# Channel mix moved ahead of the projection for tiles 8–15, with a reworked PSUM layout, transpose source, output path and tail

A Trainium2 kernel in raw Bass, reviewed for correctness before it was run.

## The reference

~~~python
import numpy as np
import jax
import jax.numpy as jnp
def _softmax(x, axis=-1):
    return jax.nn.softmax(x, axis=axis)
def _gelu(x):
    return jax.nn.gelu(x, approximate=True)
def _silu(x):
    return jax.nn.silu(x)
def _sigmoid(x):
    return jax.nn.sigmoid(x)
def _layernorm(x, axis=-1, eps=1e-05):
    m = jnp.mean(x, axis=axis, keepdims=True)
    v = jnp.var(x, axis=axis, keepdims=True)
    return (x - m) / jnp.sqrt(v + eps)
def _scatter_add(tgt, idx, src, axis=0):
    return tgt.at[idx].add(src)
def _segment_sum(src, seg, n):
    return jax.ops.segment_sum(src, seg, n)
kernel_name = 'mk_cond_resid_d2_seqx_r8_f5f0dd'
def setup_inputs(seed: int=0):
    np.random.seed(seed)
    _w = jnp.asarray
    def _rec_inputs():
        import jax
        import jax.numpy as jnp
        _rk = jax.random.key(seed)
        x = -7.109e-05 + 0.9999 * jax.random.normal(jax.random.fold_in(_rk, 1), (64, 32, 512), jnp.float32)
        _lenS = 32 - jax.random.randint(jax.random.fold_in(_rk, 7), (64,), 0, max(1, 32 // 4) + 1, jnp.int32)
        _lenS2 = 32 - jax.random.randint(jax.random.fold_in(_rk, 8), (64,), 0, max(1, 32 // 4) + 1, jnp.int32)
        itok_B_0_15 = jax.random.randint(jax.random.fold_in(_rk, 11), (64,), 0, 16, jnp.int32)
        itok_B_0_2 = jax.random.randint(jax.random.fold_in(_rk, 12), (64,), 0, 3, jnp.int32)
        return (x, itok_B_0_15, itok_B_0_2)
    x, itok_B_0_15, itok_B_0_2 = _rec_inputs()
    def _L0_cond_setup():
        import jax, jax.numpy as jnp
        import numpy as np
        NUM_CONDITIONS = 16
        IN_CH = 32
        OUT_CH = 32
        B = 64
        T = 512
        key = jax.random.key(seed)
        k_x, k_w, k_c = jax.random.split(key, 3)
        x = jax.random.normal(k_x, (B, IN_CH, T), dtype=jnp.float32)
        bound = float(np.sqrt(6.0 / IN_CH))
        weights = jax.random.uniform(k_w, (NUM_CONDITIONS, IN_CH, OUT_CH), dtype=jnp.float32, minval=-bound, maxval=bound)
        condition = jax.random.randint(k_c, (B,), 0, NUM_CONDITIONS, dtype=jnp.int64)
        return {'x': x, 'weights': weights, 'condition': condition}
    _L0_cond_all = _L0_cond_setup()
    _L0_cond_in = {k: v for k, v in _L0_cond_all.items() if k in ('weights',)}
    del _L0_cond_all
    def _L1_cond_setup():
        import jax, jax.numpy as jnp
        import numpy as np
        B, S, D_IN, D_OUT = (4, 256, 512, 512)
        R, NUM_LABELERS = (32, 5)
        LORA_SCALING = 16 / 32
        key = jax.random.key(seed)
        k1, k2, k3, k4, k5 = jax.random.split(key, 5)
        x = jax.random.normal(k1, (B, S, D_IN), dtype=jnp.float32)
        labeler_index = jax.random.randint(k2, (B,), 0, NUM_LABELERS, dtype=jnp.int64)
        W = jax.random.normal(k3, (D_OUT, D_IN), dtype=jnp.float32) * 0.02
        lora_A = jax.random.normal(k4, (NUM_LABELERS, D_IN, R), dtype=jnp.float32) * 0.02
        lora_B_w = jax.random.normal(k5, (D_OUT, R), dtype=jnp.float32) * 0.02
        return {'x': x, 'labeler_index': labeler_index, 'W': W, 'lora_A': lora_A, 'lora_B_w': lora_B_w}
    _L1_cond_all = _L1_cond_setup()
    _L1_cond_in = {k: v for k, v in _L1_cond_all.items() if k in ('W', 'lora_A', 'lora_B_w')}
    del _L1_cond_all
    return {'x': x, 'itok_B_0_15': itok_B_0_15, 'itok_B_0_2': itok_B_0_2, 'L0_cond_weights': _L0_cond_in['weights'], 'L1_cond_W': _L1_cond_in['W'], 'L1_cond_lora_A': _L1_cond_in['lora_A'], 'L1_cond_lora_B_w': _L1_cond_in['lora_B_w']}
def reference(x, itok_B_0_15, itok_B_0_2, L0_cond_weights, L1_cond_W, L1_cond_lora_A, L1_cond_lora_B_w):
    import jax
    import jax.numpy as jnp
    def _L0_cond_ref(x, weights, condition):
        import jax, jax.numpy as jnp
        import numpy as np
        NUM_CONDITIONS = 16
        IN_CH = 32
        OUT_CH = 32
        B = 64
        T = 512
        W = weights[condition]
        return jnp.einsum('bct,bcd->bdt', x, W)
    def _L1_cond_ref(x, labeler_index, W, lora_A, lora_B_w):
        import jax, jax.numpy as jnp
        import numpy as np
        B, S, D_IN, D_OUT = (4, 256, 512, 512)
        R, NUM_LABELERS = (32, 5)
        LORA_SCALING = 16 / 32
        base = jnp.einsum('bsi,oi->bso', x, W)
        labelers_A = lora_A[labeler_index]
        low = jnp.einsum('bsi,bir->bsr', x, labelers_A)
        delta = jnp.einsum('bsr,or->bso', low, lora_B_w) * LORA_SCALING
        return base + delta
    x = x + _L0_cond_ref(x, L0_cond_weights, itok_B_0_15)
    x = x + _L1_cond_ref(x, itok_B_0_2, L1_cond_W, L1_cond_lora_A, L1_cond_lora_B_w)
    return x
_drawn_inputs = setup_inputs
def setup_inputs(seed=0):
    import zlib
    import numpy as np
    out = dict(_drawn_inputs(seed))
    spreads = {}
    factors = {}
    for name, (base, spread) in spreads.items():
        noise = np.random.default_rng([zlib.crc32(name.encode()), seed]).standard_normal(out[name].shape)
        drawn = base * np.exp(spread * noise) if base else spread * noise
        out[name] = jnp.asarray(drawn.astype(out[name].dtype))
    for name, factor in factors.items():
        out[name] = (out[name] * factor).astype(out[name].dtype)
    return out
~~~

## The kernel before

This version passed the check below.

~~~python
from contextlib import ExitStack
import concourse.bass as bass
from concourse import mybir
F32 = mybir.dt.float32
F32R = mybir.dt.float32r
I32 = mybir.dt.int32
ALU = mybir.AluOpType
COPY = mybir.ActivationFunctionType.Copy
P = 128
def conditioned_lora_kernel(nc, x, cond, label, W0, W, A, Bw, out):
    B, S, T = x.shape
    NL, _, R = A.shape
    O = W.shape[0]
    BT = P // S
    TILES = B // BT
    PAIRS = TILES // 2
    QUADS = TILES // 4
    QS = 4 * BT
    HS = QS // 2
    GROUPS = ((0, 1), (2, 3), (4, 5, 6, 7), (8, 9, 10, 11), (12, 13, 14, 15))
    C = T // P
    OC = O // P
    Q = P // R
    WARM = 6
    H = O // 2
    E = O // 4
    W_ORDER = (1, 0, 3, 2)
    assert S == R == 32 and T == O == 512
    J = T // Q
    assert J == P and C == J // R and C == Q and OC == Q
    x_pair = x.rearrange("(k b) s (q j) -> k q s b j", b=2 * BT, q=Q)
    x_tile = x.rearrange("(k b) s t -> k (b s) t", b=BT)
    A_cols = A.rearrange("l (p c) r -> p l (c r)", c=C)
    Bw_cols = Bw.rearrange("(p o) r -> p (o r)", o=OC)
    out_rows = out.rearrange("(k b) s t -> k s b t", b=BT)
    W0_rows = W0.rearrange("n c d -> (n c) d")
    with ExitStack() as ctx:
        def sb(name, shape, dt=F32):
            return ctx.enter_context(nc.sbuf_tensor(name, shape, dt))
        def ps(name, shape):
            return ctx.enter_context(nc.psum_tensor(name, shape, F32))
        def sem(name):
            return ctx.enter_context(nc.semaphore(name))
        warm = sb("warm", [P, P], F32R)
        ident = sb("ident", [P, P])
        fold_id = sb("fold_id", [P, R])
        p_num = sb("p_num", [P, 1])
        group = sb("group", [P, 1])
        row_of = sb("row_of", [P, 1])
        cond_i = sb("cond_i", [1, B], I32)
        label_i = sb("label_i", [1, B], I32)
        a_at = sb("a_at", [1, B], I32)
        cond_r = sb("cond_r", [1, B], F32R)
        ones_r = sb("ones_r", [1, P], F32R)
        cond_all = sb("cond_all", [P, B])
        w0_row = sb("w0_row", [P, TILES], I32)
        w_sb = sb("w_sb", [P, OC, T])
        a_sb = sb("a_sb", [P, NL * C * R])
        a_sel = sb("a_sel", [P, B, C * R])
        bw_sb = sb("bw_sb", [P, OC, R])
        bw_rep = sb("bw_rep", [P, OC, Q, R])
        b_stack = sb("b_stack", [P, O], F32R)
        m_hi = sb("m_hi", [P, C, O], F32R)
        m_lo = sb("m_lo", [P, C, O], F32R)
        w0_sel = sb("w0_sel", [P, TILES, S])
        x_rows = sb("x_rows", [P, 2, T])
        x_sb = sb("x_sb", [P, 2, 2, BT, J])
        xt = sb("xt", [P, 2, 2, C, P])
        xt_hi = sb("xt_hi", [P, 2, C, 2 * P], F32R)
        xt_lo = sb("xt_lo", [P, 2, C, 2 * P], F32R)
        mix = sb("mix", [P, 4, S])
        u_sb = sb("u_sb", [P, 4, O])
        low_rep = sb("low_rep", [P, 4, Q, R])
        low_stack = sb("low_stack", [P, 4 * P], F32R)
        y_sb = sb("y_sb", [P, QUADS - 1, BT, O])
        y_two = sb("y_two", [P, BT, H])
        y_one = sb("y_one", [P, 2, BT, E])
        p_y = [ps(f"p_y{i}", [P, O]) for i in range(4)]
        p_u = [ps(f"p_u{i}", [P, O]) for i in range(2)]
        p_low = ps("p_low", [P, O])
        p_fold = ps("p_fold", [P, O])
        p_end = [p_u[0], p_u[1], p_low, p_fold]
        s_cond_in = sem("s_cond_in")
        s_label_in = sem("s_label_in")
        s_bw_in = sem("s_bw_in")
        s_a_in = sem("s_a_in")
        s_w_in = [sem(f"s_w_in{i}") for i in range(OC)]
        s_rows_in = [sem(f"s_rows_in{i}") for i in range(2)]
        s_x_in = [sem(f"s_x_in{i}") for i in range(2)]
        s_w0_in = [sem(f"s_w0_in{i}") for i in range(QUADS)]
        s_y_out = sem("s_y_out")
        s_warm = sem("s_warm")
        s_pool = sem("s_pool")
        s_group = sem("s_group")
        s_ones = sem("s_ones")
        s_cond = sem("s_cond")
        s_cond_all = sem("s_cond_all")
        s_cond_sb = sem("s_cond_sb")
        s_row_of = sem("s_row_of")
        s_w0_row = sem("s_w0_row")
        s_a_at = sem("s_a_at")
        s_a_pool = sem("s_a_pool")
        s_a_act = sem("s_a_act")
        s_diag = sem("s_diag")
        s_diag_right = sem("s_diag_right")
        s_bw_rep = sem("s_bw_rep")
        s_bT = sem("s_bT")
        s_bhi = sem("s_bhi")
        s_blo = sem("s_blo")
        s_m = sem("s_m")
        s_mhi = sem("s_mhi")
        s_mlo = sem("s_mlo")
        s_rows_t = sem("s_rows_t")
        s_rows_xt = sem("s_rows_xt")
        s_xt = sem("s_xt")
        s_xhi = sem("s_xhi")
        s_xlo = sem("s_xlo")
        s_low = sem("s_low")
        s_low_rep = sem("s_low_rep")
        s_fold = sem("s_fold")
        s_stack = sem("s_stack")
        s_stack_lo = sem("s_stack_lo")
        s_u = sem("s_u")
        s_u_even = sem("s_u_even")
        s_u_odd = sem("s_u_odd")
        s_mix = sem("s_mix")
        s_y = sem("s_y")
        s_y_copied = sem("s_y_copied")
        s_two = sem("s_two")
        s_one = sem("s_one")
        s_end_act = sem("s_end_act")
        s_end_dve = sem("s_end_dve")
        left, right = slice(0, H), slice(H, O)
        halves = (left, right)
        blk = ctx.enter_context(nc.Block())
        @blk.sync
        def _(sp):
            def load(p, slot):
                for q in range(Q):
                    sp.dma_start(x_sb[R * q:R * (q + 1), slot].rearrange("s u b j -> s (u b) j"),
                                 x_pair[p, q]).then_inc(s_x_in[slot], 16)
            def store(k):
                sp.wait_ge(s_y_copied, BT * (k + 1))
                for j in range(4):
                    sp.dma_start(out_rows[4 * k + j], y_sb[S * j:S * (j + 1), k]).then_inc(s_y_out, 16)
            def load_next(p):
                sp.wait_ge(s_xt, 2 * (p - 2))
                load(p, p % 2)
            sp.dma_start(x_rows[:, 0], x_tile[0]).then_inc(s_rows_in[0], 16)
            for o in W_ORDER:
                sp.dma_start(w_sb[:, o], W[P * o:P * (o + 1), :]).then_inc(s_w_in[o], 16)
            sp.dma_start(x_rows[:, 1], x_tile[1]).then_inc(s_rows_in[1], 16)
            sp.dma_start(a_sb[:].rearrange("p (l n) -> p l n", l=NL), A_cols).then_inc(s_a_in, 16)
            load(1, 1)
            load(2, 0)
            load_next(3)
            load_next(4)
            load_next(5)
            store(0)
            load_next(6)
            load_next(7)
            store(1)
            store(2)
            sp.wait_ge(s_two, BT)
            for j in range(4):
                sp.dma_start(out_rows[TILES - 4 + j // 2][:, :, halves[j % 2]],
                             y_two[S * j:S * (j + 1)]).then_inc(s_y_out, 16)
            sp.wait_ge(s_one, BT)
            for j in range(4):
                sp.dma_start(out_rows[TILES - 2][:, :, E * j:E * (j + 1)],
                             y_one[S * j:S * (j + 1), 0]).then_inc(s_y_out, 16)
            sp.wait_ge(s_end_act, 2)
            sp.wait_ge(s_end_dve, 2)
            for j in range(2):
                sp.dma_start(out_rows[TILES - 1][:, :, E * j:E * (j + 1)],
                             y_one[S * j:S * (j + 1), 1]).then_inc(s_y_out, 16)
            sp.wait_ge(s_y_out, 16 * (4 * (QUADS - 1) + 12))
        @blk.gpsimd
        def _(pool):
            nc.gpsimd.iota(p_num[:], pattern=[[0, 1]], base=0, channel_multiplier=1,
                           allow_small_or_imprecise_dtypes=True).then_inc(s_pool, 1)
            pool.wait_ge(s_pool, 1)
            nc.gpsimd.memset(ident[:], 0.0).then_inc(s_pool, 1)
            pool.wait_ge(s_pool, 2)
            nc.gpsimd.affine_select(out=ident[:], in_=ident[:], compare_op=ALU.not_equal, fill=1.0, base=0,
                                    pattern=[[-1, P]], channel_multiplier=1).then_inc(s_pool, 1)
            pool.wait_ge(s_pool, 3)
            nc.gpsimd.memset(fold_id[:], 0.0).then_inc(s_pool, 1)
            for j in range(Q):
                pool.wait_ge(s_pool, 4 + j)
                nc.gpsimd.affine_select(out=fold_id[:], in_=fold_id[:], compare_op=ALU.not_equal, fill=1.0,
                                        base=-R * j, pattern=[[-1, R]], channel_multiplier=1).then_inc(s_pool, 1)
            pool.wait_ge(s_cond_in, 16)
            nc.gpsimd.tensor_copy(cond_r[:], cond_i[:]).then_inc(s_cond, 1)
            pool.wait_ge(s_label_in, 16)
            nc.gpsimd.tensor_scalar(label_i[:], label_i[:], 0, NL - 1, ALU.max, ALU.min).then_inc(s_a_at, 1)
            pool.wait_ge(s_a_at, 1)
            nc.gpsimd.tensor_scalar(a_at[:], label_i[:], C * R, None, ALU.mult).then_inc(s_a_at, 1)
            for o in W_ORDER[2:]:
                pool.wait_ge(s_w_in[o], 16)
                w_diag = w_sb[:, o, P * o:P * (o + 1)]
                nc.gpsimd.tensor_tensor(w_diag, w_diag, ident[:], ALU.add).then_inc(s_diag_right, 1)
            def gather(t):
                nc.gpsimd.indirect_dma_start(
                    out=w0_sel[:, t, :], out_offset=None, in_=W0_rows,
                    in_offset=bass.IndirectOffsetOnAxis(ap=w0_row[:, t:t + 1], axis=0),
                ).then_inc(s_w0_in[t // 4], 16)
            def select_a(k):
                first = QS * k
                _, ats = nc.values_load_multi_w_load_instructions(
                    a_at[0:1, first:first + HS], engines=(mybir.EngineType.Pool,), min_val=0,
                    max_val=(NL - 1) * C * R,
                    skip_runtime_bounds_check_because="the label was clamped to 0..NL-1 on the chip")
                for i in range(HS):
                    nc.gpsimd.tensor_copy(a_sel[:, first + i], a_sb[:, bass.ds(ats[i], C * R)]).then_inc(s_a_pool, 1)
            def mix_of(k):
                pool.wait_ge(s_w0_in[k], 64)
                if k:
                    pool.wait_ge(s_y, k)
                nc.gpsimd.tensor_tensor(mix[:], w0_sel[:, 4 * k:4 * k + 4],
                                        fold_id[:].unsqueeze(1).broadcast_to([P, 4, S]), ALU.add).then_inc(s_mix, 1)
            pool.wait_ge(s_group, BT)
            pool.wait_ge(s_row_of, 1)
            pool.wait_ge(s_cond_sb, 1)
            cond_v = cond_all[:].rearrange("p (k b) -> p b k", b=BT)
            for j in range(BT):
                quarter = slice(R * j, R * (j + 1))
                if j:
                    pool.wait_ge(s_w0_row, j)
                nc.gpsimd.tensor_scalar(w0_row[quarter], cond_v[quarter, j], float(S), row_of[quarter, 0:1],
                                        ALU.mult, ALU.add).then_inc(s_w0_row, 1)
            pool.wait_ge(s_w0_row, BT)
            pool.wait_ge(s_a_at, 2)
            pool.wait_ge(s_a_in, 16)
            select_a(0)
            for t in range(4):
                gather(t)
            select_a(1)
            mix_of(0)
            for k in range(1, QUADS):
                for t in range(4 * k, 4 * k + 4):
                    gather(t)
                if k < QUADS - 1:
                    select_a(k + 1)
                mix_of(k)
        @blk.scalar
        def _(act):
            act.dma_start(cond_i[:], cond.unsqueeze(0)).then_inc(s_cond_in, 16)
            act.dma_start(label_i[:], label.unsqueeze(0)).then_inc(s_label_in, 16)
            act.dma_start(bw_sb[:].rearrange("p o r -> p (o r)"), Bw_cols).then_inc(s_bw_in, 16)
            def split_rows(u, bank):
                act.wait_ge(s_rows_t, u + 1)
                nc.scalar.activation(xt_hi[:, 0, :, P * u:P * (u + 1)],
                                     bank[:].rearrange("p (c r) -> p c r", c=C), COPY).then_inc(s_xhi, 1)
            def split_x(t):
                slot, u = t // 2 % 2, t % 2
                act.wait_ge(s_xt, t - 1)
                if t >= 4:
                    act.wait_ge(s_u, 2 * (t // 2) - 2)
                nc.scalar.activation(xt_hi[:, slot, :, P * u:P * (u + 1)], xt[:, slot, u], COPY).then_inc(s_xhi, 1)
            def copy_u(t, bank):
                act.wait_ge(s_u, t + 1)
                nc.scalar.activation(u_sb[:, t % 4], bank[:], COPY).then_inc(s_u_even, 1)
            def copy_y(k, i):
                act.wait_ge(s_y, k + 1)
                nc.scalar.activation(y_sb[:, k, i], p_y[i][:], COPY).then_inc(s_y_copied, 1)
            def split_m(half, b):
                act.wait_ge(s_m, 2 * half + b + 1)
                nc.scalar.activation(m_hi[:, 2 * b:2 * b + 2, halves[half]],
                                     p_y[2 * half + b][:].rearrange("p (c o) -> p c o", c=2), COPY).then_inc(s_mhi, 1)
            def keep_rows(u, bank):
                act.wait_ge(s_xlo, u + 1)
                nc.scalar.activation(xt[:, 0, u], bank[:].rearrange("p (c r) -> p c r", c=C), COPY).then_inc(s_rows_xt, 1)
            def select_a(k):
                first = QS * k + HS
                if k == 0:
                    act.wait_ge(s_a_at, 2)
                    act.wait_ge(s_a_in, 16)
                _, ats = nc.values_load_multi_w_load_instructions(
                    a_at[0:1, first:first + HS], engines=(mybir.EngineType.Activation,), min_val=0,
                    max_val=(NL - 1) * C * R,
                    skip_runtime_bounds_check_because="the label was clamped to 0..NL-1 on the chip")
                for i in range(HS):
                    nc.scalar.activation(a_sel[:, first + i], a_sb[:, bass.ds(ats[i], C * R)], COPY).then_inc(s_a_act, 1)
            def stack_low(g):
                cols = slice(P * (GROUPS[g][0] % 4), P * (GROUPS[g][-1] % 4 + 1))
                act.wait_ge(s_fold, g + 1)
                nc.scalar.activation(low_stack[:, cols], p_fold[:, cols], COPY).then_inc(s_stack, 1)
            split_rows(0, p_low)
            act.wait_ge(s_bw_in, 16)
            nc.scalar.activation(bw_rep[:], bw_sb[:].unsqueeze(2).broadcast_to([P, OC, Q, R]), COPY).then_inc(s_bw_rep, 1)
            split_m(0, 0)
            split_m(0, 1)
            split_rows(1, p_fold)
            split_m(1, 0)
            split_m(1, 1)
            keep_rows(0, p_low)
            keep_rows(1, p_fold)
            act.wait_ge(s_bT, 1)
            nc.scalar.activation(b_stack[:].rearrange("q (p o) -> q p o", o=OC),
                                 p_y[0][:].rearrange("q (o p) -> q p o", o=OC), COPY, scale=0.5).then_inc(s_bhi, 1)
            split_x(2)
            split_x(3)
            select_a(0)
            stack_low(0)
            copy_u(0, p_u[0])
            select_a(1)
            stack_low(1)
            copy_u(2, p_y[2])
            split_x(4)
            split_x(5)
            for k in range(1, QUADS):
                split_x(4 * k + 2)
                split_x(4 * k + 3)
                stack_low(k + 1)
                copy_y(k - 1, 0)
                copy_y(k - 1, 1)
                copy_u(4 * k, p_u[0])
                copy_y(k - 1, 2)
                copy_y(k - 1, 3)
                if k < QUADS - 1:
                    split_x(4 * k + 4)
                    split_x(4 * k + 5)
                    select_a(k + 1)
                copy_u(4 * k + 2, p_u[0])
            for i in range(BT):
                act.wait_ge(s_y, QUADS)
                nc.scalar.activation(y_two[:, i], p_y[i][:, 0:H], COPY).then_inc(s_two, 1)
            for i in range(BT):
                act.wait_ge(s_y, QUADS + 1)
                nc.scalar.activation(y_one[:, 0, i], p_y[i][:, 0:E], COPY).then_inc(s_one, 1)
            for i in range(2):
                act.wait_ge(s_y, QUADS + 2)
                nc.scalar.activation(y_one[:, 1, i], p_u[i][:, 0:E], COPY).then_inc(s_end_act, 1)
            act.wait_ge(s_end_act, 2)
            act.wait_ge(s_end_dve, 2)
            for j in range(2, 4):
                act.dma_start(out_rows[TILES - 1][:, :, E * j:E * (j + 1)],
                              y_one[S * j:S * (j + 1), 1]).then_inc(s_y_out, 16)
        @blk.vector
        def _(dve):
            def transpose_x(t):
                p, u = t // 2, t % 2
                slot = p % 2
                if u == 0:
                    dve.wait_ge(s_x_in[slot], 16 * Q * ((p + 1) // 2))
                    if p >= 3:
                        dve.wait_ge(s_xlo, 2 * p - 2)
                        dve.wait_ge(s_low, (p - 2) // 2 + 2)
                if p == 2:
                    dve.wait_ge(s_low, 1)
                nc.vector.transpose(xt[:, slot, u].rearrange("p c (b s) -> p c b s", s=S),
                                    x_sb[:, slot, u].rearrange("p b (i c) -> p c b i", c=C)).then_inc(s_xt, 1)
            def split_rows(u, bank):
                dve.wait_ge(s_xhi, u + 1)
                cols = slice(P * u, P * (u + 1))
                nc.vector.tensor_tensor(xt_lo[:, 0, :, cols], bank[:].rearrange("p (c r) -> p c r", c=C),
                                        xt_hi[:, 0, :, cols].bitcast(F32), ALU.subtract).then_inc(s_xlo, 1)
            def split_x(t):
                slot, u = t // 2 % 2, t % 2
                dve.wait_ge(s_xhi, t + 1)
                cols = slice(P * u, P * (u + 1))
                nc.vector.tensor_tensor(xt_lo[:, slot, :, cols], xt[:, slot, u], xt_hi[:, slot, :, cols].bitcast(F32),
                                        ALU.subtract).then_inc(s_xlo, 1)
            def copy_u(t, bank, cols=slice(0, O), part=0):
                dve.wait_ge(s_u, t + 1 + part)
                nc.vector.tensor_copy(u_sb[:, t % 4, cols], bank[:, cols]).then_inc(s_u_odd, 1)
            def copy_low(g):
                n = len(GROUPS[g])
                dve.wait_ge(s_low, g + 1)
                nc.vector.tensor_copy(low_rep[:, 0:n], p_low[:, 0:R * n].rearrange("p (u r) -> p u r", u=n).unsqueeze(2)
                                      .broadcast_to([P, n, Q, R])).then_inc(s_low_rep, 1)
            def rest_of_low(g):
                cols = slice(P * (GROUPS[g][0] % 4), P * (GROUPS[g][-1] % 4 + 1))
                dve.wait_ge(s_stack, g + 1)
                nc.vector.tensor_tensor(low_stack[2 * R:P, cols], p_fold[2 * R:P, cols],
                                        low_stack[2 * R:P, cols].bitcast(F32), ALU.subtract).then_inc(s_stack_lo, 1)
            def diag_w(k):
                o = W_ORDER[k]
                dve.wait_ge(s_w_in[o], 16)
                w_diag = w_sb[:, o, P * o:P * (o + 1)]
                nc.vector.tensor_tensor(w_diag, w_diag, ident[:], ALU.add).then_inc(s_diag, 1)
            def split_m(half, b):
                dve.wait_ge(s_mhi, 2 * half + b + 1)
                two, cols = slice(2 * b, 2 * b + 2), halves[half]
                nc.vector.tensor_tensor(m_lo[:, two, cols], p_y[2 * half + b][:].rearrange("p (c o) -> p c o", c=2),
                                        m_hi[:, two, cols].bitcast(F32), ALU.subtract).then_inc(s_mlo, 1)
            nc.vector.memset(warm[:].bitcast(F32), 1.0).then_inc(s_warm, 1)
            for j in range(BT):
                nc.vector.memset(group[R * j:R * (j + 1)], float(j)).then_inc(s_group, 1)
            dve.wait_ge(s_group, BT)
            dve.wait_ge(s_pool, 1)
            nc.vector.scalar_tensor_tensor(row_of[:], group[:], -float(R), p_num[:], ALU.mult,
                                           ALU.add).then_inc(s_row_of, 1)
            dve.wait_ge(s_warm, 1)
            nc.vector.tensor_copy(ones_r[:], warm[0:1, :].bitcast(F32)).then_inc(s_ones, 1)
            dve.wait_ge(s_pool, 3)
            diag_w(0)
            diag_w(1)
            split_rows(0, p_low)
            dve.wait_ge(s_cond_all, 1)
            nc.vector.tensor_copy(cond_all[:], p_fold[:, 0:B]).then_inc(s_cond_sb, 1)
            split_m(0, 0)
            split_m(0, 1)
            split_rows(1, p_fold)
            split_m(1, 0)
            split_m(1, 1)
            transpose_x(2)
            transpose_x(3)
            split_x(2)
            split_x(3)
            copy_low(0)
            dve.wait_ge(s_bhi, 1)
            for j in (1, 3):
                at = slice(R * j, R * (j + 1))
                nc.vector.scalar_tensor_tensor(b_stack[at].rearrange("q (p o) -> q p o", o=OC),
                                               p_y[0][at].rearrange("q (o p) -> q p o", o=OC), 0.5,
                                               b_stack[at].bitcast(F32).rearrange("q (p o) -> q p o", o=OC),
                                               ALU.mult, ALU.subtract).then_inc(s_blo, 1)
            transpose_x(4)
            rest_of_low(0)
            transpose_x(5)
            copy_u(1, p_u[1])
            copy_low(1)
            transpose_x(6)
            rest_of_low(1)
            transpose_x(7)
            copy_u(3, p_y[3])
            for k in range(1, QUADS):
                t = 4 * k
                more = k < QUADS - 1
                copy_low(k + 1)
                if k == 1:
                    split_x(4)
                    split_x(5)
                if more:
                    transpose_x(t + 4)
                rest_of_low(k + 1)
                split_x(t + 2)
                split_x(t + 3)
                if more:
                    transpose_x(t + 5)
                copy_u(t + 1, p_u[1])
                if more:
                    split_x(t + 4)
                    split_x(t + 5)
                    transpose_x(t + 6)
                    transpose_x(t + 7)
                    copy_u(t + 3, p_u[1])
            copy_u(TILES - 1, p_u[1], left)
            copy_u(TILES - 1, p_low, right, part=1)
            for i in range(2, BT):
                dve.wait_ge(s_y, QUADS + 2)
                nc.vector.tensor_copy(y_one[:, 1, i], p_end[i][:, 0:E]).then_inc(s_end_dve, 1)
        @blk.tensor
        def _(pe):
            mm = nc.tensor.matmul
            def low_group(g):
                for t in GROUPS[g]:
                    at = t - GROUPS[g][0]
                    quad, half = t // 4, t // 2 % 2
                    if t % 2 == 0:
                        if half == 0:
                            pe.wait_ge(s_a_pool, HS * (quad + 1))
                        else:
                            pe.wait_ge(s_a_act, HS * (quad + 1))
                    if t < 2:
                        pe.wait_ge(s_rows_xt, t + 1)
                    else:
                        pe.wait_ge(s_xt, t - 1)
                    for c in range(C):
                        for b in range(BT):
                            last = mm(p_low[S * b:S * (b + 1), R * at:R * (at + 1)],
                                      xt[:, half, t % 2, c, S * b:S * (b + 1)],
                                      a_sel[:, BT * t + b, R * c:R * (c + 1)], start=(c == 0), stop=(c == C - 1))
                last.then_inc(s_low, 1)
            def spread_low(g):
                pe.wait_ge(s_low_rep, g + 1)
                for t in GROUPS[g]:
                    last = mm(p_fold[:, P * (t % 4):P * (t % 4 + 1)], low_rep[:, t - GROUPS[g][0]], ident[:],
                              start=(t == GROUPS[g][0]), stop=(t == GROUPS[g][-1]), is_transpose=True)
                last.then_inc(s_fold, 1)
            def main_tile(bank, slot, u, cols=slice(0, O), half=None, chunks=range(C)):
                to = bank[:, cols]
                rows = slice(P * u, P * (u + 1))
                for c in chunks:
                    if half is not None:
                        pe.wait_ge(s_mlo, 2 * half + c // 2 + 1)
                    mm(to, xt_hi[:, slot, c, rows], m_hi[:, c, cols], start=(c == 0 and half != 1), stop=False)
                    mm(to, xt_hi[:, slot, c, rows], m_lo[:, c, cols], start=False, stop=False)
                    mm(to, xt_lo[:, slot, c, rows], m_hi[:, c, cols], start=False, stop=False)
            def delta_tile(bank, u, cols=slice(0, O)):
                mm(bank[:, cols], low_stack[:, P * u:P * (u + 1)], b_stack[:, cols],
                   start=False, stop=True).then_inc(s_u, 1)
            def mix_product(to, cols, i, j, tile, at):
                return mm(to[S * j:S * (j + 1), cols], mix[S * i:S * (i + 1), tile], u_sb[S * i:S * (i + 1), tile, at],
                          start=True, stop=True)
            def mix_quad():
                for i in range(BT):
                    for j in range(4):
                        last = mix_product(p_y[i], slice(0, O), i, j, j, slice(0, O))
                last.then_inc(s_y, 1)
            def mix_two():
                for i in range(BT):
                    for j in range(4):
                        last = mix_product(p_y[i], left, i, j, j // 2, halves[j % 2])
                last.then_inc(s_y, 1)
            def mix_one(banks, tile):
                for i in range(BT):
                    for j in range(4):
                        last = mix_product(banks[i], slice(0, E), i, j, tile, slice(E * j, E * (j + 1)))
                last.then_inc(s_y, 1)
            def transpose_w(k):
                half, o = k // 2, W_ORDER[k]
                rows_t = w_sb[:, o].rearrange("p (t c) -> p c t", c=C)
                for c in range(C):
                    at = H * (c % 2) + P * (o % 2)
                    last = mm(p_y[2 * half + c // 2][:, at:at + P], rows_t[:, c], ident[:],
                              start=(k % 2 == 0 and c % 2 == 0), stop=(k % 2 == 1 and c % 2 == 1), is_transpose=True)
                    if k % 2 == 1 and c % 2 == 1:
                        last.then_inc(s_m, 1)
            def transpose_rows(u, bank):
                pe.wait_ge(s_rows_in[u], 16)
                rows_t = x_rows[:, u].rearrange("p (t c) -> p c t", c=C)
                for c in range(C):
                    last = mm(bank[:, P * c:P * (c + 1)], rows_t[:, c], ident[:], start=(c == 0), stop=(c == C - 1),
                              is_transpose=True)
                last.then_inc(s_rows_t, 1)
            def transpose_b(bank):
                pe.wait_ge(s_bw_rep, 1)
                for o in range(OC):
                    last = mm(bank[:, P * o:P * (o + 1)], bw_rep[:, o], ident[:],
                              start=(o == 0), stop=(o == OC - 1), is_transpose=True)
                last.then_inc(s_bT, 1)
            pe.wait_ge(s_warm, 1)
            for i in range(WARM):
                mm(p_low[:], warm[:], warm[:].unsqueeze(1).broadcast_to([P, 4, P]), start=True, stop=True)
            pe.wait_ge(s_pool, 3)
            transpose_rows(0, p_low)
            pe.wait_ge(s_cond, 1)
            pe.wait_ge(s_ones, 1)
            mm(p_fold[:, 0:B], ones_r[:], cond_r[:], start=True, stop=True).then_inc(s_cond_all, 1)
            pe.wait_ge(s_diag, 1)
            transpose_w(0)
            pe.wait_ge(s_diag, 2)
            transpose_w(1)
            pe.wait_ge(s_diag_right, 1)
            transpose_w(2)
            pe.wait_ge(s_diag_right, 2)
            transpose_w(3)
            pe.wait_ge(s_cond_sb, 1)
            transpose_rows(1, p_fold)
            pe.wait_ge(s_xlo, 1)
            main_tile(p_u[0], 0, 0, left, half=0)
            transpose_b(p_y[0])
            pe.wait_ge(s_xlo, 2)
            main_tile(p_u[1], 0, 1, left, half=0)
            main_tile(p_u[0], 0, 0, right, half=1)
            main_tile(p_u[1], 0, 1, right, half=1)
            low_group(0)
            pe.wait_ge(s_xlo, 3)
            main_tile(p_y[2], 1, 0, chunks=(0, 1))
            spread_low(0)
            main_tile(p_y[2], 1, 0, chunks=(2, 3))
            pe.wait_ge(s_bhi, 1)
            pe.wait_ge(s_blo, 2)
            pe.wait_ge(s_stack_lo, 1)
            delta_tile(p_u[0], 0)
            delta_tile(p_u[1], 1)
            low_group(1)
            pe.wait_ge(s_xlo, 4)
            main_tile(p_y[3], 1, 1, chunks=(0, 1))
            spread_low(1)
            main_tile(p_y[3], 1, 1, chunks=(2, 3))
            pe.wait_ge(s_stack_lo, 2)
            delta_tile(p_y[2], 2)
            delta_tile(p_y[3], 3)
            def begin_quad(k):
                low_group(k + 1)
                pe.wait_ge(s_u_even, 2 * k)
                pe.wait_ge(s_u_odd, 2 * k)
                pe.wait_ge(s_mix, k)
                if k > 1:
                    pe.wait_ge(s_y_copied, BT * (k - 1))
                mix_quad()
                spread_low(k + 1)
                pe.wait_ge(s_xlo, 4 * k + 1)
                main_tile(p_u[0], 0, 0)
                pe.wait_ge(s_stack_lo, k + 2)
                delta_tile(p_u[0], 0)
                pe.wait_ge(s_xlo, 4 * k + 2)
                main_tile(p_u[1], 0, 1)
                delta_tile(p_u[1], 1)
                pe.wait_ge(s_u_even, 2 * k + 1)
                pe.wait_ge(s_xlo, 4 * k + 3)
                main_tile(p_u[0], 1, 0)
                delta_tile(p_u[0], 2)
                pe.wait_ge(s_u_odd, 2 * k + 1)
                pe.wait_ge(s_xlo, 4 * k + 4)
            for k in range(1, QUADS - 1):
                begin_quad(k)
                main_tile(p_u[1], 1, 1)
                delta_tile(p_u[1], 3)
            begin_quad(QUADS - 1)
            pe.wait_ge(s_mix, QUADS)
            pe.wait_ge(s_y_copied, BT * (QUADS - 1))
            mix_two()
            main_tile(p_u[1], 1, 1, left)
            delta_tile(p_u[1], 3, left)
            main_tile(p_low, 1, 1, right)
            delta_tile(p_low, 3, right)
            pe.wait_ge(s_u_even, TILES // 2)
            pe.wait_ge(s_two, BT)
            mix_one(p_y, 2)
            pe.wait_ge(s_u_odd, TILES // 2 + 1)
            mix_one(p_end, 3)
_INS = ["x", "itok_B_0_15", "itok_B_0_2", "L0_cond_weights", "L1_cond_W", "L1_cond_lora_A", "L1_cond_lora_B_w"]
def kernel(**inputs):
    import numpy as np
    import concourse.bacc as bacc
    from concourse.bass_utils import run_bass_kernel_spmd
    nc = bacc.Bacc("TRN2", target_bir_lowering=False, num_devices=1)
    arrays, args = {}, []
    for name in _INS:
        a = np.ascontiguousarray(inputs[name])
        arrays[f"in_{name}"] = a
        args.append(nc.dram_tensor(f"in_{name}", a.shape, mybir.dt.from_np(a.dtype), kind="ExternalInput").ap())
    shape = inputs["x"].shape
    out = nc.dram_tensor("out_0", shape, F32, kind="ExternalOutput").ap()
    conditioned_lora_kernel(nc, *args, out)
    r = run_bass_kernel_spmd(nc, [arrays], core_ids=[0])
    return r.results[0]["out_0"]
~~~

## The change

The per-batch 32×32 channel mix and the column projection commute, so the second half of the tiles is mixed first, straight from row-layout loads into PSUM. The vector engine then transposes those results out of PSUM in place of a reordered DMA load. The projection of these tiles is already the final answer, so it is copied to `y_rows` and stored in whole 128-partition rows. This removes the mix stages and small strided stores from the kernel's tail, and gives each quad its own `mix` slot so that the pool engine need not wait for the tensor engine.

~~~diff
--- before.py
+++ after.py
@@ -32,8 +32,12 @@
     x_tile = x.rearrange("(k b) s t -> k (b s) t", b=BT)
     A_cols = A.rearrange("l (p c) r -> p l (c r)", c=C)
     Bw_cols = Bw.rearrange("(p o) r -> p (o r)", o=OC)
     out_rows = out.rearrange("(k b) s t -> k s b t", b=BT)
+    FIRST_PRE = 8
+    x_two = x.rearrange("(k u b) s t -> k (b s) u t", u=2, b=BT)
+    out_tile = out.rearrange("(k b) s t -> k (b s) t", b=BT)
+    MIX_ORDER = (0, 2, 1, 3)
     W0_rows = W0.rearrange("n c d -> (n c) d")
     with ExitStack() as ctx:
         def sb(name, shape, dt=F32):
             return ctx.enter_context(nc.sbuf_tensor(name, shape, dt))
@@ -67,26 +71,27 @@
         x_sb = sb("x_sb", [P, 2, 2, BT, J])
         xt = sb("xt", [P, 2, 2, C, P])
         xt_hi = sb("xt_hi", [P, 2, C, 2 * P], F32R)
         xt_lo = sb("xt_lo", [P, 2, C, 2 * P], F32R)
-        mix = sb("mix", [P, 4, S])
+        mix = sb("mix", [P, TILES, S])
+        x_pre = sb("x_pre", [P, TILES - FIRST_PRE, T])
         u_sb = sb("u_sb", [P, 4, O])
         low_rep = sb("low_rep", [P, 4, Q, R])
         low_stack = sb("low_stack", [P, 4 * P], F32R)
-        y_sb = sb("y_sb", [P, QUADS - 1, BT, O])
-        y_two = sb("y_two", [P, BT, H])
-        y_one = sb("y_one", [P, 2, BT, E])
-        p_y = [ps(f"p_y{i}", [P, O]) for i in range(4)]
+        y_sb = sb("y_sb", [P, 2, BT, O])
+        y_rows = sb("y_rows", [P, TILES - FIRST_PRE, O])
+        p_four = ps("p_y", [P, 4, O])
+        p_y = [p_four[:, i] for i in range(4)]
         p_u = [ps(f"p_u{i}", [P, O]) for i in range(2)]
         p_low = ps("p_low", [P, O])
         p_fold = ps("p_fold", [P, O])
-        p_end = [p_u[0], p_u[1], p_low, p_fold]
         s_cond_in = sem("s_cond_in")
         s_label_in = sem("s_label_in")
         s_bw_in = sem("s_bw_in")
         s_a_in = sem("s_a_in")
         s_w_in = [sem(f"s_w_in{i}") for i in range(OC)]
         s_rows_in = [sem(f"s_rows_in{i}") for i in range(2)]
+        s_pre_in = [sem(f"s_pre_in{i}") for i in range(2)]
         s_x_in = [sem(f"s_x_in{i}") for i in range(2)]
         s_w0_in = [sem(f"s_w0_in{i}") for i in range(QUADS)]
         s_y_out = sem("s_y_out")
         s_warm = sem("s_warm")
@@ -125,12 +130,9 @@
         s_u_odd = sem("s_u_odd")
         s_mix = sem("s_mix")
         s_y = sem("s_y")
         s_y_copied = sem("s_y_copied")
-        s_two = sem("s_two")
-        s_one = sem("s_one")
-        s_end_act = sem("s_end_act")
-        s_end_dve = sem("s_end_dve")
+        s_pre = sem("s_pre")
         left, right = slice(0, H), slice(H, O)
         halves = (left, right)
         blk = ctx.enter_context(nc.Block())
         @blk.sync
@@ -153,29 +155,27 @@
             sp.dma_start(a_sb[:].rearrange("p (l n) -> p l n", l=NL), A_cols).then_inc(s_a_in, 16)
             load(1, 1)
             load(2, 0)
             load_next(3)
-            load_next(4)
-            load_next(5)
+            def load_pre(k):
+                for i in range(2):
+                    at = 4 * (k - 2) + 2 * i
+                    sp.dma_start(x_pre[:, at:at + 2], x_two[2 * k + i]).then_inc(s_pre_in[k - 2], 16)
+            load_pre(2)
             store(0)
-            load_next(6)
-            load_next(7)
+            load_pre(3)
             store(1)
-            store(2)
-            sp.wait_ge(s_two, BT)
-            for j in range(4):
-                sp.dma_start(out_rows[TILES - 4 + j // 2][:, :, halves[j % 2]],
-                             y_two[S * j:S * (j + 1)]).then_inc(s_y_out, 16)
-            sp.wait_ge(s_one, BT)
-            for j in range(4):
-                sp.dma_start(out_rows[TILES - 2][:, :, E * j:E * (j + 1)],
-                             y_one[S * j:S * (j + 1), 0]).then_inc(s_y_out, 16)
-            sp.wait_ge(s_end_act, 2)
-            sp.wait_ge(s_end_dve, 2)
-            for j in range(2):
-                sp.dma_start(out_rows[TILES - 1][:, :, E * j:E * (j + 1)],
-                             y_one[S * j:S * (j + 1), 1]).then_inc(s_y_out, 16)
-            sp.wait_ge(s_y_out, 16 * (4 * (QUADS - 1) + 12))
+            for t in range(FIRST_PRE, TILES - 1):
+                if t % 2 == 0:
+                    sp.wait_ge(s_u_even, t // 2 + 1)
+                else:
+                    sp.wait_ge(s_u_odd, t // 2 + 1)
+                sp.dma_start(out_tile[t], y_rows[:, t - FIRST_PRE]).then_inc(s_y_out, 16)
+            sp.wait_ge(s_u_even, TILES // 2 + 1)
+            sp.dma_start(out_tile[TILES - 1][:, left], y_rows[:, TILES - 1 - FIRST_PRE, left]).then_inc(s_y_out, 16)
+            sp.wait_ge(s_u_odd, TILES // 2)
+            sp.dma_start(out_tile[TILES - 1][:, right], y_rows[:, TILES - 1 - FIRST_PRE, right]).then_inc(s_y_out, 16)
+            sp.wait_ge(s_y_out, 16 * (8 + TILES - FIRST_PRE + 1))
         @blk.gpsimd
         def _(pool):
             nc.gpsimd.iota(p_num[:], pattern=[[0, 1]], base=0, channel_multiplier=1,
                            allow_small_or_imprecise_dtypes=True).then_inc(s_pool, 1)
@@ -214,11 +214,9 @@
                 for i in range(HS):
                     nc.gpsimd.tensor_copy(a_sel[:, first + i], a_sb[:, bass.ds(ats[i], C * R)]).then_inc(s_a_pool, 1)
             def mix_of(k):
                 pool.wait_ge(s_w0_in[k], 64)
-                if k:
-                    pool.wait_ge(s_y, k)
-                nc.gpsimd.tensor_tensor(mix[:], w0_sel[:, 4 * k:4 * k + 4],
+                nc.gpsimd.tensor_tensor(mix[:, 4 * k:4 * k + 4], w0_sel[:, 4 * k:4 * k + 4],
                                         fold_id[:].unsqueeze(1).broadcast_to([P, 4, S]), ALU.add).then_inc(s_mix, 1)
             pool.wait_ge(s_group, BT)
             pool.wait_ge(s_row_of, 1)
             pool.wait_ge(s_cond_sb, 1)
@@ -236,14 +234,15 @@
             for t in range(4):
                 gather(t)
             select_a(1)
             mix_of(0)
-            for k in range(1, QUADS):
+            for k in MIX_ORDER[1:]:
                 for t in range(4 * k, 4 * k + 4):
                     gather(t)
-                if k < QUADS - 1:
-                    select_a(k + 1)
+                if k == 2:
+                    select_a(2)
                 mix_of(k)
+            select_a(3)
         @blk.scalar
         def _(act):
             act.dma_start(cond_i[:], cond.unsqueeze(0)).then_inc(s_cond_in, 16)
             act.dma_start(label_i[:], label.unsqueeze(0)).then_inc(s_label_in, 16)
@@ -259,9 +258,10 @@
                     act.wait_ge(s_u, 2 * (t // 2) - 2)
                 nc.scalar.activation(xt_hi[:, slot, :, P * u:P * (u + 1)], xt[:, slot, u], COPY).then_inc(s_xhi, 1)
             def copy_u(t, bank):
                 act.wait_ge(s_u, t + 1)
-                nc.scalar.activation(u_sb[:, t % 4], bank[:], COPY).then_inc(s_u_even, 1)
+                to = u_sb[:, t % 4] if t < FIRST_PRE else y_rows[:, t - FIRST_PRE]
+                nc.scalar.activation(to, bank[:], COPY).then_inc(s_u_even, 1)
             def copy_y(k, i):
                 act.wait_ge(s_y, k + 1)
                 nc.scalar.activation(y_sb[:, k, i], p_y[i][:], COPY).then_inc(s_y_copied, 1)
             def split_m(half, b):
@@ -309,49 +309,44 @@
             copy_u(2, p_y[2])
             split_x(4)
             split_x(5)
             for k in range(1, QUADS):
-                split_x(4 * k + 2)
-                split_x(4 * k + 3)
+                t = 4 * k
+                split_x(t + 2)
+                split_x(t + 3)
                 stack_low(k + 1)
-                copy_y(k - 1, 0)
-                copy_y(k - 1, 1)
-                copy_u(4 * k, p_u[0])
-                copy_y(k - 1, 2)
-                copy_y(k - 1, 3)
                 if k < QUADS - 1:
-                    split_x(4 * k + 4)
-                    split_x(4 * k + 5)
+                    for i in range(BT):
+                        copy_y(k - 1, i)
+                    copy_u(t, p_u[0])
                     select_a(k + 1)
-                copy_u(4 * k + 2, p_u[0])
-            for i in range(BT):
-                act.wait_ge(s_y, QUADS)
-                nc.scalar.activation(y_two[:, i], p_y[i][:, 0:H], COPY).then_inc(s_two, 1)
-            for i in range(BT):
-                act.wait_ge(s_y, QUADS + 1)
-                nc.scalar.activation(y_one[:, 0, i], p_y[i][:, 0:E], COPY).then_inc(s_one, 1)
-            for i in range(2):
-                act.wait_ge(s_y, QUADS + 2)
-                nc.scalar.activation(y_one[:, 1, i], p_u[i][:, 0:E], COPY).then_inc(s_end_act, 1)
-            act.wait_ge(s_end_act, 2)
-            act.wait_ge(s_end_dve, 2)
-            for j in range(2, 4):
-                act.dma_start(out_rows[TILES - 1][:, :, E * j:E * (j + 1)],
-                              y_one[S * j:S * (j + 1), 1]).then_inc(s_y_out, 16)
+                    split_x(t + 4)
+                    split_x(t + 5)
+                    copy_u(t + 2, p_u[0])
+            copy_u(TILES - 4, p_y[0])
+            copy_u(TILES - 2, p_y[2])
+            act.wait_ge(s_u, TILES)
+            nc.scalar.activation(y_rows[:, TILES - 1 - FIRST_PRE, left], p_y[3][:, left], COPY).then_inc(s_u_even, 1)
         @blk.vector
         def _(dve):
             def transpose_x(t):
                 p, u = t // 2, t % 2
                 slot = p % 2
                 if u == 0:
-                    dve.wait_ge(s_x_in[slot], 16 * Q * ((p + 1) // 2))
+                    if t < FIRST_PRE:
+                        dve.wait_ge(s_x_in[slot], 16 * Q * ((p + 1) // 2))
                     if p >= 3:
                         dve.wait_ge(s_xlo, 2 * p - 2)
                         dve.wait_ge(s_low, (p - 2) // 2 + 2)
                 if p == 2:
                     dve.wait_ge(s_low, 1)
+                if t < FIRST_PRE:
+                    rows = x_sb[:, slot, u]
+                else:
+                    dve.wait_ge(s_pre, t - FIRST_PRE + 1)
+                    rows = p_four[:, :, P * (t % 4):P * (t % 4 + 1)]
                 nc.vector.transpose(xt[:, slot, u].rearrange("p c (b s) -> p c b s", s=S),
-                                    x_sb[:, slot, u].rearrange("p b (i c) -> p c b i", c=C)).then_inc(s_xt, 1)
+                                    rows.rearrange("p b (i c) -> p c b i", c=C)).then_inc(s_xt, 1)
             def split_rows(u, bank):
                 dve.wait_ge(s_xhi, u + 1)
                 cols = slice(P * u, P * (u + 1))
                 nc.vector.tensor_tensor(xt_lo[:, 0, :, cols], bank[:].rearrange("p (c r) -> p c r", c=C),
@@ -363,9 +358,10 @@
                 nc.vector.tensor_tensor(xt_lo[:, slot, :, cols], xt[:, slot, u], xt_hi[:, slot, :, cols].bitcast(F32),
                                         ALU.subtract).then_inc(s_xlo, 1)
             def copy_u(t, bank, cols=slice(0, O), part=0):
                 dve.wait_ge(s_u, t + 1 + part)
-                nc.vector.tensor_copy(u_sb[:, t % 4, cols], bank[:, cols]).then_inc(s_u_odd, 1)
+                to = u_sb[:, t % 4, cols] if t < FIRST_PRE else y_rows[:, t - FIRST_PRE, cols]
+                nc.vector.tensor_copy(to, bank[:, cols]).then_inc(s_u_odd, 1)
             def copy_low(g):
                 n = len(GROUPS[g])
                 dve.wait_ge(s_low, g + 1)
                 nc.vector.tensor_copy(low_rep[:, 0:n], p_low[:, 0:R * n].rearrange("p (u r) -> p u r", u=n).unsqueeze(2)
@@ -427,32 +423,26 @@
             transpose_x(7)
             copy_u(3, p_y[3])
             for k in range(1, QUADS):
                 t = 4 * k
-                more = k < QUADS - 1
                 copy_low(k + 1)
                 if k == 1:
                     split_x(4)
                     split_x(5)
-                if more:
-                    transpose_x(t + 4)
                 rest_of_low(k + 1)
                 split_x(t + 2)
                 split_x(t + 3)
-                if more:
+                if k < QUADS - 1:
+                    transpose_x(t + 4)
                     transpose_x(t + 5)
-                copy_u(t + 1, p_u[1])
-                if more:
+                    transpose_x(t + 6)
+                    copy_u(t + 1, p_u[1])
+                    transpose_x(t + 7)
                     split_x(t + 4)
                     split_x(t + 5)
-                    transpose_x(t + 6)
-                    transpose_x(t + 7)
                     copy_u(t + 3, p_u[1])
-            copy_u(TILES - 1, p_u[1], left)
-            copy_u(TILES - 1, p_low, right, part=1)
-            for i in range(2, BT):
-                dve.wait_ge(s_y, QUADS + 2)
-                nc.vector.tensor_copy(y_one[:, 1, i], p_end[i][:, 0:E]).then_inc(s_end_dve, 1)
+            copy_u(TILES - 3, p_y[1])
+            copy_u(TILES - 1, p_u[0], right, part=1)
         @blk.tensor
         def _(pe):
             mm = nc.tensor.matmul
             def low_group(g):
@@ -491,26 +481,25 @@
                     mm(to, xt_lo[:, slot, c, rows], m_hi[:, c, cols], start=False, stop=False)
             def delta_tile(bank, u, cols=slice(0, O)):
                 mm(bank[:, cols], low_stack[:, P * u:P * (u + 1)], b_stack[:, cols],
                    start=False, stop=True).then_inc(s_u, 1)
-            def mix_product(to, cols, i, j, tile, at):
-                return mm(to[S * j:S * (j + 1), cols], mix[S * i:S * (i + 1), tile], u_sb[S * i:S * (i + 1), tile, at],
-                          start=True, stop=True)
-            def mix_quad():
+            def mix_quad(k):
                 for i in range(BT):
                     for j in range(4):
-                        last = mix_product(p_y[i], slice(0, O), i, j, j, slice(0, O))
+                        last = mm(p_y[i][S * j:S * (j + 1)], mix[S * i:S * (i + 1), 4 * k + j],
+                                  u_sb[S * i:S * (i + 1), j], start=True, stop=True)
                 last.then_inc(s_y, 1)
-            def mix_two():
-                for i in range(BT):
-                    for j in range(4):
-                        last = mix_product(p_y[i], left, i, j, j // 2, halves[j % 2])
-                last.then_inc(s_y, 1)
-            def mix_one(banks, tile):
-                for i in range(BT):
-                    for j in range(4):
-                        last = mix_product(banks[i], slice(0, E), i, j, tile, slice(E * j, E * (j + 1)))
-                last.then_inc(s_y, 1)
+            def pre_mix(k):
+                pe.wait_ge(s_mix, MIX_ORDER.index(k) + 1)
+                pe.wait_ge(s_pre_in[k - 2], 32)
+                pe.wait_ge(s_y_copied, BT * (k - 1))
+                for u in range(4):
+                    for i in range(BT):
+                        for j in range(4):
+                            last = mm(p_y[i][S * j:S * (j + 1), P * u:P * (u + 1)], mix[S * i:S * (i + 1), 4 * k + u],
+                                      x_pre[S * i:S * (i + 1), 4 * (k - 2) + u, P * j:P * (j + 1)],
+                                      start=True, stop=True)
+                    last.then_inc(s_pre, 1)
             def transpose_w(k):
                 half, o = k // 2, W_ORDER[k]
                 rows_t = w_sb[:, o].rearrange("p (t c) -> p c t", c=C)
                 for c in range(C):
@@ -574,47 +563,51 @@
             main_tile(p_y[3], 1, 1, chunks=(2, 3))
             pe.wait_ge(s_stack_lo, 2)
             delta_tile(p_y[2], 2)
             delta_tile(p_y[3], 3)
-            def begin_quad(k):
+            for k in range(1, QUADS - 1):
                 low_group(k + 1)
                 pe.wait_ge(s_u_even, 2 * k)
                 pe.wait_ge(s_u_odd, 2 * k)
-                pe.wait_ge(s_mix, k)
-                if k > 1:
-                    pe.wait_ge(s_y_copied, BT * (k - 1))
-                mix_quad()
+                pe.wait_ge(s_mix, MIX_ORDER.index(k - 1) + 1)
+                mix_quad(k - 1)
                 spread_low(k + 1)
                 pe.wait_ge(s_xlo, 4 * k + 1)
                 main_tile(p_u[0], 0, 0)
                 pe.wait_ge(s_stack_lo, k + 2)
                 delta_tile(p_u[0], 0)
                 pe.wait_ge(s_xlo, 4 * k + 2)
-                main_tile(p_u[1], 0, 1)
+                main_tile(p_u[1], 0, 1, chunks=(0,))
+                pre_mix(k + 1)
+                main_tile(p_u[1], 0, 1, chunks=(1, 2, 3))
                 delta_tile(p_u[1], 1)
                 pe.wait_ge(s_u_even, 2 * k + 1)
                 pe.wait_ge(s_xlo, 4 * k + 3)
                 main_tile(p_u[0], 1, 0)
                 delta_tile(p_u[0], 2)
                 pe.wait_ge(s_u_odd, 2 * k + 1)
                 pe.wait_ge(s_xlo, 4 * k + 4)
-            for k in range(1, QUADS - 1):
-                begin_quad(k)
                 main_tile(p_u[1], 1, 1)
                 delta_tile(p_u[1], 3)
-            begin_quad(QUADS - 1)
-            pe.wait_ge(s_mix, QUADS)
-            pe.wait_ge(s_y_copied, BT * (QUADS - 1))
-            mix_two()
-            main_tile(p_u[1], 1, 1, left)
-            delta_tile(p_u[1], 3, left)
-            main_tile(p_low, 1, 1, right)
-            delta_tile(p_low, 3, right)
-            pe.wait_ge(s_u_even, TILES // 2)
-            pe.wait_ge(s_two, BT)
-            mix_one(p_y, 2)
-            pe.wait_ge(s_u_odd, TILES // 2 + 1)
-            mix_one(p_end, 3)
+            low_group(QUADS)
+            pe.wait_ge(s_xlo, TILES - 3)
+            main_tile(p_y[0], 0, 0, chunks=(0, 1))
+            spread_low(QUADS)
+            main_tile(p_y[0], 0, 0, chunks=(2, 3))
+            pe.wait_ge(s_stack_lo, QUADS + 1)
+            delta_tile(p_y[0], 0)
+            pe.wait_ge(s_xlo, TILES - 2)
+            main_tile(p_y[1], 0, 1)
+            delta_tile(p_y[1], 1)
+            pe.wait_ge(s_xlo, TILES - 1)
+            main_tile(p_y[2], 1, 0)
+            delta_tile(p_y[2], 2)
+            pe.wait_ge(s_xlo, TILES)
+            main_tile(p_y[3], 1, 1, left)
+            delta_tile(p_y[3], 3, left)
+            pe.wait_ge(s_u_even, TILES // 2 - 2)
+            main_tile(p_u[0], 1, 1, right)
+            delta_tile(p_u[0], 3, right)
 _INS = ["x", "itok_B_0_15", "itok_B_0_2", "L0_cond_weights", "L1_cond_W", "L1_cond_lora_A", "L1_cond_lora_B_w"]
 def kernel(**inputs):
     import numpy as np
     import concourse.bacc as bacc
~~~

## The check

The check is the build for the chip, then a run in the instruction-level simulator with its race detector on. The run must end, and the outputs must be finite and agree with the reference within bounds. The ways it can end:

A. it passes
B. a data race: two accesses to the same memory (SBUF, PSUM or DRAM) that nothing orders, a PSUM bank conflict among them
C. a semaphore race: a wait that different increments can meet, or an increment or clear that is not ordered with a wait and can change what the wait sees
D. deadlock or hang: instructions wait on each other for ever, whether the build finds the cycle, the simulator stops, or the run times out
E. NaN or inf turns up in an output or on the way
F. wrong values: finite, but they differ from the reference by more than the check allows
G. a read of memory that was never written or still holds another tile's data, or an access out of bounds
H. the build refuses the kernel: no space, an operand or instruction that the hardware rules do not allow, or a check of the builder such as low-precision accumulation
I. the chip stops the program with an error

## The review, before the run

**Layout and values.** `pre_mix` puts batch i, channel s, column 128j+n of tile 4k+u at `p_four[32j+s, i, 128u+n]`. `x_sb` holds x at `[32q+s, slot, u, b, n]`. The transpose view `p_four[:, :, P*(t%4):P*(t%4+1)]` therefore has the same meaning as `x_sb[:, slot, u]`. `x_two[2k+i]` gives tiles 4k+2i and 4k+2i+1, matching `x_pre[:, at:at+2]`. Main-tile rows are (b s), matching `out_tile`. Swapping the two products is algebraically exact.

**Space.** SBUF comes to about 170 KiB per partition. PSUM is 4+2+1+1 banks. Each matmul output stays inside one bank.

**Mix.** The pool produces quads 0, 2, 1, 3. The PE waits `MIX_ORDER.index(k)+1`, which is 1, 2, 3, 4 for those quads. The slots are disjoint, so dropping the `s_y` wait is safe. `select_a(3)` comes last and brings `s_a_pool` to 32, which `low_group(QUADS)` needs. No wait in the pool now names a semaphore that the PE raises.

**Copy counts.**
- `s_u_even` goes 0, 2, 4, …, 14 and then left of 15, which is 9; the store of the left half waits 9.
- `s_u_odd` reaches 8; the right half waits 8.
- `s_u` reaches 17; the last copy waits 17.
- `s_y_out` gets 8+7+2 = 17 DMAs, and the final wait is 16·17.

**Transposes.**
- For t=8, `s_xlo>=6`, `s_low>=3` and `s_pre>=1` cover the old readers of xt slot 0.
- For t=10, `s_xlo>=8` is met because splits 6 and 7 precede it on DVE.
- Tiles 12 and 14 work the same way with 10 and 12.
- No wait cycle was found: `pre_mix` needs only `s_mix`, `s_pre_in` and `s_y_copied`, and ACT does its four `copy_y` before anything that needs later PE work.

**p_y reuse between stages.**
- `pre_mix(2)` waits `s_y_copied>=4`, and `pre_mix(3)` waits 8.
- `mix_quad(1)` follows `low_group(3)`, whose `s_xt>=10` means transposes 8–11 are done.
- `main_tile(p_y[0], …)` in the tail follows `s_xt>=14`.
- In the tail, `p_u[0]` is free after `s_u_even>=6`. The left and right halves of tile 15 sit in different banks.

**Written bits.** Each pre-mix matmul is a whole group with `start=True, stop=True`. A later start in the same bank and quadrant clears bits, not data. `low_group` already relies on this.

**Least trusted: inside `pre_mix`.** The loop is `for u in range(4)` outermost, and each u writes all four banks and all four quadrants: `p_y[i][S*j:S*(j+1), P*u:P*(u+1)]`. After u=0 it does `last.then_inc(s_pre, 1)` and goes straight on to u=1.

DVE wakes on `dve.wait_ge(s_pre, t - FIRST_PRE + 1)` and reads columns 0–127 of all four banks. The PE is meanwhile writing columns 128–255 of those same banks and quadrants. No wait on `s_xt` separates them until the next `low_group`. Bytes are disjoint, banks are not.

The Trainium skill's PSUM page says two engines on one bank and 32-partition quadrant collide even at disjoint columns, and asks for semaphores per bank rather than per address. Sixteen fp32 matmuls per u are a long window, so the overlap with transposes 8–10 and 12–14 is real, not only formal. Only the last transpose of each quad, after `s_pre` 4 or 8, is free of it.

Elsewhere the kernel keeps engines on separate banks: `copy_u(TILES - 1, p_u[0], right, part=1)` sits beside `p_y[3]` left, and `split_m` is released per bank. This is the one place that does not. A detector that tracks only bytes would let it through.

Chances: A 0.29, B 0.62, C 0.01, D 0.02, E 0.01, F 0.02, G 0.01, H 0.02, I 0.00.

Forecast: B

## The result

The version failed with a data race.

~~~text
PsumBankConflict: PSUM bank conflict (core 0): DVE READ(p_y) and the earlier PE WRITE(p_y) both use PSUM bank 0, partitions 0-31, and nothing orders them: the earlier instruction is PE instruction #312 and engine DVE is only synchronized with PE instructions through #295. Two engines may not access one 2048-byte PSUM bank within the same 32-partition quadrant at the same time, reads included and whether or not their bytes overlap (here partitions 0-31 on PE and 0-127 on DVE): the bank is one single-ported RAM per partition and the hardware does not arbitrate. On trn2 the NEFF runs to completion and NRT reports TRAINIUM_NC_ERROR_TYPE_PSUM_COLLISION (NRT_EXEC_COMPLETED_WITH_ERR, code 1004), a colliding read can return corrupted data and a colliding Activation or DVE write is mostly dropped; measured for every pairing of a PE write, an Activation read or write and a DVE read or write in one block, clean across quadrants and across banks. Order the two with a semaphore wait, or put them on different banks. (neuron-cc's scheduler fences such pairs, in a pass concourse does not run; Tile serializes the accesses to each PSUM bank.)
Prior Instruction I-1286 :  PE Matmult out=[dt.float32@p_y_set+256:[[2048, 32], [1, 128]]] in=[dt.float32@x_pre_set+1024:[[4096, 32], [1, 128]], dt.float32@mix_set+320:[[512, 32], [1, 32]]] start_tensor_calc=True stop_tensor_calc=True tile_size=(32, 32) tile_position=(0, 0) 
Current Instruction I-856 : DVE StreamTranspose wait:S[s_pre]>=1 out=[dt.float32@xt_set:[[2048, 128], [1, 512]]] in=[dt.float32@p_y_set:[[2048, 128], [1, 4], [512, 4], [4, 32]]]  update:S[s_xt]++1
~~~

## The repair

A later version passed the same check. Against the failing version:

~~~diff
--- before.py
+++ after.py
@@ -342,7 +342,7 @@
                 if t < FIRST_PRE:
                     rows = x_sb[:, slot, u]
                 else:
-                    dve.wait_ge(s_pre, t - FIRST_PRE + 1)
+                    dve.wait_ge(s_pre, t // 4 - 1)
                     rows = p_four[:, :, P * (t % 4):P * (t % 4 + 1)]
                 nc.vector.transpose(xt[:, slot, u].rearrange("p c (b s) -> p c b s", s=S),
                                     rows.rearrange("p b (i c) -> p c b i", c=C)).then_inc(s_xt, 1)
@@ -498,7 +498,7 @@
                             last = mm(p_y[i][S * j:S * (j + 1), P * u:P * (u + 1)], mix[S * i:S * (i + 1), 4 * k + u],
                                       x_pre[S * i:S * (i + 1), 4 * (k - 2) + u, P * j:P * (j + 1)],
                                       start=True, stop=True)
-                    last.then_inc(s_pre, 1)
+                last.then_inc(s_pre, 1)
             def transpose_w(k):
                 half, o = k // 2, W_ORDER[k]
                 rows_t = w_sb[:, o].rearrange("p (t c) -> p c t", c=C)
~~~

## Which parts matter

Each of these was run through the same check:

- only the part of the repair at lines 345 to 345 (from `dve.wait_ge(s_pre, t - FIRST_PRE + 1)`) of the failing version: failed with a data race, as before
- only the part of the repair at lines 501 to 501 (from `last.then_inc(s_pre, 1)`) of the failing version: deadlocked ("DeadlockException: Deadlock detected! / simulate(): machine quiescent with 6 timeline(s) still parked — deadlock: /   core 0 I-1344: parked on SemWait { wait: SyncWait { sync_type: semaphore, id: 152, ant_name: Some("s_u_odd"), wait_mode: sem_ge_imm, wait_value: Some(3), wait_reg: None }, receive_overhead_ns: 12 }")

## Why

The fault lies between `pre_mix` on the tensor engine and `transpose_x` on the vector engine.

`pre_mix` runs `for u in range(4)` outermost. Each value of u issues 16 matmuls, which write columns `P * u:P * (u + 1)` of all four banks `p_y[i]` in all four quadrants. In the failing version `last.then_inc(s_pre, 1)` stood inside that loop, so `s_pre` rose after every u while the next u went straight back into the same banks. The vector engine waited on `dve.wait_ge(s_pre, t - FIRST_PRE + 1)`, then read 128 columns of all four banks. The bytes are disjoint, but the banks and quadrants are shared.

The printed instructions fit this count:
- **The read.** It carries `wait:S[s_pre]>=1`, starts at `p_y_set` and writes at `xt_set`. A wait value of 1 means t = 8.
- **The write.** Its output is `p_y_set+256`, so u = 2 with i = 0 and j = 0. `x_pre_set+1024` is slot 2 of `x_pre`, and `mix_set+320` is slot 10 of `mix`, so k = 2.
- **The order.** If #295 is the last matmul of u = 0, which raises `s_pre` to 1, then #296 to #311 are u = 1 and #312 is the first of u = 2. That is the reported write to bank 0, partitions 0-31.

No wait puts #312 before or after the read. No wait stands between the matmuls of `pre_mix`. The tensor engine's first wait on `s_xt` after them is in the next trip's `low_group(k + 1)`. `pe.wait_ge(s_u_odd, 2 * k + 1)`, which depends on transposes 8 to 10 through the vector engine's order, also comes after the last of them. By the same arithmetic, transposes 9, 10 and 12 to 14 have the same gap. The check stopped before any of them could be reported.

The repair has two parts:
- Line 501 moves the increment out of the u loop. `s_pre` becomes 1 after all 64 matmuls of `pre_mix(2)` and 2 after `pre_mix(3)`.
- Line 345 waits `t // 4 - 1`, which is 1 for tiles 8 to 11 and 2 for tiles 12 to 15.

Every transpose now follows the last write of its quad. The next writes to these banks, `mix_quad(1)` and the tail's `main_tile(p_y[0], ...)`, come after `low_group` waits that need `s_xt` at 10 and at 14. This is a real ordering, so it cures the fault. Its price is the overlap between transposing one tile and mixing the next.

The two runs of single parts show that both lines are needed.

**Line 345 alone** left the race. The wait of 1 was still met after u = 0. By the same count, tiles 9 and 10 could also start before their own columns were written. Tile 11 stands behind `copy_u(t + 1, p_u[1])`, whose `s_u` wait is met only after all of `pre_mix(2)`.

**Line 501 alone** deadlocked on `s_u_odd` at 3. Only `pe.wait_ge(s_u_odd, 2 * k + 1)` with k = 1 has that value. In code order:
- The vector engine's trip k = 1 has `transpose_x(t + 5)`, tile 9, before `copy_u(t + 1, p_u[1])`, tile 5, which would be the third `s_u_odd` increment.
- Tile 9 still waited for `s_pre` 2, an increment that now sits at the end of `pre_mix(3)`.
- The tensor engine reaches `pre_mix(3)` only in trip k = 2, after its `s_u_odd` wait in trip k = 1.

So the tensor engine waits for the vector engine's copy, and the vector engine waits for a later tensor engine trip.

The repair leaves everything else in the change as it was: `MIX_ORDER`, the `mix` slots, `y_rows`, the stores and the tail. The passing run used all of them.

The evidence does not settle why #312 is named rather than #296, which touches the same bank and quadrant. It also does not show how long the two accesses would overlap in time.

## On a chip

Yes, if the two accesses overlap in time, which nothing shown measures for this kernel. The Trainium skill's page "PSUM — Partial Sum Buffer" reports that a tensor engine write and a vector engine read on one bank and quadrant, even at disjoint columns, end the run with error 1004 and can return wrong data, and the tool message says the same. The code makes overlap likely, because up to 48 more matmuls into the same banks follow the increment that releases the first transpose.

## The review in hindsight

The review chose B and named the right pair. The deciding step was to follow `s_pre` past its increment to what the tensor engine does next: "After u=0 it does `last.then_inc(s_pre, 1)` and goes straight on to u=1." It then asked whether the banks were disjoint, not only the bytes: "Bytes are disjoint, banks are not."

It also closed the other direction by finding that no `s_xt` wait intervenes "until the next `low_group`". Its statement that only the last transpose of each quad is free of the gap agrees with the counts, since waits of 4 and 8 come after every write of their quads.

The 0.29 left on a pass reflects its stated doubt that a detector might track bytes only. The message settles that point: the check counts banks and quadrants. The places it called safe, such as the copy counts, the tail banks and the mix order, are unchanged in the version that passed.

## What to carry to other kernels

When a producer signals part-way through filling a PSUM tile, look at what it writes next: if the next part lies in the same 2 KiB bank and 32-partition quadrant, that write and a consumer on another engine must be ordered, one after the other, however disjoint the columns are. Signalling once the whole bank is finished, or giving each part its own bank, closes this gap. Check as well that the next write to the bank waits for the consumer.

When the number of increments on a semaphore changes, recount every wait on it in the same step. Here each half alone failed, one with the old race and the other with a deadlock.
